# A change to a kernel

A Trainium2 kernel in raw Bass. Each change is traced through the code before it is run; then its result is given, and at the end why.

## The inputs

From the reference program:

~~~python
kernel_name = 'mk_decoder_postln_d1_seqx_r4_54f300'
~~~

The reference program's inputs, by name, type and shape:

~~~text
x: float32 [1, 2048, 256]
ctx_1024: float32 [1, 1601, 256]
L0_attn_wq: float32 [256, 256]
L0_attn_bq: float32 [256]
L0_attn_wk: float32 [256, 256]
L0_attn_bk: float32 [256]
L0_attn_wv: float32 [256, 256]
L0_attn_bv: float32 [256]
L0_attn_wo: float32 [256, 256]
L0_attn_bo: float32 [256]
L0_xattn_learnable_matrix: float32 [256, 256]
L0_ffn_shared_w1: float32 [1024, 256]
L0_ffn_shared_w2: float32 [256, 1024]
L0_ffn_experts_w1: float32 [8, 1024, 256]
L0_ffn_experts_w2: float32 [8, 256, 1024]
L0_ffn_gate_w: float32 [8, 256]
~~~

## The kernel

This version passes the check below. Parts that the changes do not touch are left out, as marked.

~~~python
import numpy as np
import concourse.bass as bass
from concourse import mybir
from contextlib import ExitStack
S = 2048
D = 256
H = 16
DH = D // H
CTX = 1601
HID = 1024
NE = 8
P = 128
DC = D // P
NT = S // P
QB = 512
NQ = S // QB
TPQ = QB // P
HC = HID // P
# ... lines 19 to 21 left out
NX = NE + 1
WE = 2 * DC * HID
WU = NX * WE // H
TB = 2
# ... lines 26 to 31 stand in the diff
MROW = 96
ZROW = SLOTS * DH
NSTACK = 4
# ... lines 35 to 38 left out
VW = 32
# ... lines 40 to 79 left out
def load_stack(sp, qstack, kstack, q_split, k_split, h, slot, signal):
    for s in range(SLOTS):
        for dst, src, half in ((qstack, q_split, s // 2), (kstack, k_split, s % 2)):
            sp.dma_start(dst[s * DH:(s + 1) * DH, slot, :], src[half, bass.ds(h * DH, DH), :]).then_inc(signal, 16)
def entries_before(h, kind, n, last):
    order = RING_OF_LAST if last else RING_OF_HEAD
    return h * NENTRY + (NFIRST + order.index((kind, n)) + 1)
def decoder_layer(nc, x, xT, ctx_n, ctxT, wq, wk, wv, wo, b_qk, bv, bo, lm, w_all, gT, out):
    f32, f16, bf16, u32 = mybir.dt.float32, mybir.dt.float16, mybir.dt.bfloat16, mybir.dt.uint32
    ALU = mybir.AluOpType
    ACT = mybir.ActivationFunctionType
    X = mybir.AxisListType.X
# ... lines 92 to 111 stand in the diff
            attn = two.enter_context(nc.sbuf_tensor("attn", [P, NT, DH + D], f32))
            with ExitStack() as three:
                bo_rows = three.enter_context(nc.sbuf_tensor("bo_rows", [P, D], f32))
                values = three.enter_context(nc.sbuf_tensor("values", [P, H, NT, VW], f32))
                qstack = three.enter_context(nc.sbuf_tensor("qstack", [P, NSTACK, S], f16))
                kstack = three.enter_context(nc.sbuf_tensor("kstack", [P, NSTACK, S], f16))
# ... lines 118 to 120 left out
                project(nc, f32, f16, ALU, ACT, x, xT, ctx_n, ctxT, wq, wk, wv, wo, b_qk, bv, bo, lm, gT,
                        q_split, k_split, sorted_x, res, wo_split, xm, gate_split, bo_rows, ident32, eps_col,
                        attn, values, qstack, kstack, ident16, hide_keys, partial, X)
# ... lines 124 to 131 stand in the diff
    es = ExitStack()
    with es:
        def sb(name, shape, dt):
            return es.enter_context(nc.sbuf_tensor(name, shape, dt))
        def sem(name):
            return es.enter_context(nc.semaphore(name))
        xT_sb = sb("xT_sb", [P, DC, S], f32)
        x_split = sb("x_split", [P, 2, DC, S], f16)
        w_in = sb("w_in", [P, 4, DC, D], f32)
        w_split = sb("w_split", [P, 3, 2, DC, D], f16)
        g_in = sb("g_in", [P, DC, NE], f32)
        lm_sb = sb("lm_sb", [P, DC, D], f32)
        ctxT_sb = sb("ctxT_sb", [P, DC, CTX], f32)
        ctx_sb = sb("ctx_sb", [P, CT, D], f32)
        t_act = sb("t_act", [P, CT, D], f32)
        b_cols = sb("b_cols", [P, 2, DC], f32)
# ... lines 148 to 154 stand in the diff
        tps = [es.enter_context(nc.psum_tensor(f"tps{i}", [P, D], f32)) for i in range(2)]
        mps = es.enter_context(nc.psum_tensor("mps", [P, DC, D], f32))
        xT_in = [sem(f"xT_in{q}") for q in range(NQ)]
        qk_w_in, vo_w_in, small_in, ctx_in, res_in = sem("qk_w_in"), sem("vo_w_in"), sem("small_in"), sem("ctx_in"), sem("res_in")
        first_stack_in, piece_ready, piece_done = sem("first_stack_in"), sem("piece_ready"), sem("piece_done")
        rows_zeroed, rows_stored = sem("rows_zeroed"), sem("rows_stored")
        pool_zeroed, pool_done, stacks_set = sem("pool_zeroed"), sem("pool_done"), sem("stacks_set")
        hi_done, split_done = sem("hi_done"), sem("split_done")
        qk_ready, qk_copied, qk_hi, qk_lo = sem("qk_ready"), sem("qk_copied"), sem("qk_hi"), sem("qk_lo")
        qk_stored = [sem(f"qk_stored{n}") for n in range(4)]
        bias_scaled = sem("bias_scaled")
        v_ready, v_done = sem("v_ready"), sem("v_done")
        t_ready, t_done, m_ready, m_copied = sem("t_ready"), sem("t_done"), sem("m_ready"), sem("m_copied")
        block = es.enter_context(nc.Block())
        @block.sync
        def _(sp):
# ... lines 171 to 186 left out
                    for half in range(2):
                        sp.dma_start((q_split, k_split)[what][half, c * P:(c + 1) * P, q * QB:(q + 1) * QB],
                                     qk16[:, n, half, :]).then_inc(qk_stored[n], 16)
# ... lines 190 to 199 stand in the diff
        def _(act):
            nc.scalar.dma_start(b_cols[:], b_qk).then_inc(small_in, 16)
            nc.scalar.dma_start(g_in[:], gT.rearrange("(c p) n -> p c n", p=P)).then_inc(small_in, 16)
# ... lines 203 to 209 left out
            def first_half_x(q):
                cols = slice(q * QB, (q + 1) * QB)
# ... lines 212 to 226 left out
            nc.scalar.activation(wo_split[:, 0], w_in[:, 3], ACT.Copy).then_inc(hi_done, 1)
            nc.scalar.activation(gate_split[:, 0], g_in[:], ACT.Copy).then_inc(hi_done, 1)
            for t in range(CT):
                n = P if t < CT - 1 else CLAST
                act.wait_ge(t_ready, t + 1)
# ... lines 232 to 238 stand in the diff
            nc.gpsimd.memset(ident16[:], 0.0).then_inc(pool_zeroed, 1)
            nc.gpsimd.memset(hide_keys[:], 0.0).then_inc(pool_zeroed, 1)
            nc.gpsimd.memset(partial[:], NEG * 10.0).then_inc(pool_done, 1)
            pool.wait_ge(pool_zeroed, 4)
            nc.gpsimd.affine_select(out=ident16[:], in_=ident16[:], compare_op=ALU.not_equal, fill=1.0,
                                    base=0, pattern=[[-1, P]], channel_multiplier=1).then_inc(pool_done, 1)
            nc.gpsimd.affine_select(out=hide_keys[:], in_=hide_keys[:], compare_op=ALU.is_ge, fill=NEG,
                                    base=0, pattern=[[-1, P]], channel_multiplier=1).then_inc(pool_done, 1)
            nc.gpsimd.affine_select(out=ident32[:], in_=ident32[:], compare_op=ALU.not_equal, fill=1.0,
                                    base=0, pattern=[[-1, P]], channel_multiplier=1).then_inc(pool_done, 1)
# ... lines 249 to 256 left out
        def _(dve):
            def second_half(lo, hi, whole_, n):
                dve.wait_ge(hi_done, n)
                nc.vector.tensor_tensor(lo, whole_, hi, ALU.subtract).then_inc(split_done, 1)
# ... lines 261 to 265 left out
            for g in range(4 * NQ):
# ... lines 267 to 273 left out
                nc.vector.tensor_tensor(qk16[:, g % 4, 1], qk32[:, g % 2], qk16[:, g % 4, 0],
                                        ALU.subtract).then_inc(qk_lo, 1)
# ... lines 276 to 278 left out
            def take_piece(n):
                dve.wait_ge(piece_ready, n + 1)
                reduce_piece(nc, X, ALU, proj[n % 2], partial, n).then_inc(piece_done, 1)
            for t in range(NT):
                dve.wait_ge(v_ready, t + 1)
                nc.vector.tensor_tensor(values[:, :, t, 0:DH], vps[t % 2][:].rearrange("p (h d) -> p h d", d=DH),
                                        bv_rows[:].rearrange("p (h d) -> p h d", d=DH), ALU.add).then_inc(v_done, 1)
# ... lines 286 to 352 left out
def attend(nc, f32, f16, bf16, ALU, ACT, X, q_split, k_split, w_all, w_split_d, res, bo_rows, ident32, attn, values,
           qstack, kstack, ident16, hide_keys, partial):
    es = ExitStack()
    with es:
        def sb(name, shape, dt):
            return es.enter_context(nc.sbuf_tensor(name, shape, dt))
        def sem(name):
            return es.enter_context(nc.semaphore(name))
# ... lines 361 to 374 left out
        ring = [es.enter_context(nc.psum_tensor(f"ring{i}", [P, QB], f32)) for i in range(NRING)]
# ... lines 376 to 427 left out
        def _(pool):
# ... lines 429 to 436 left out
            nc.gpsimd.affine_select(out=hide_queries[:], in_=hide_queries[:], compare_op=ALU.is_ge, fill=NEG,
                                    base=0, pattern=[[1, P]], channel_multiplier=-1).then_inc(const_done, 1)
            for r in range(P // VW):
                pool.wait_ge(const_zero, 2 + r)
                nc.gpsimd.affine_select(out=fold[:], in_=fold[:], compare_op=ALU.not_equal, fill=1.0,
                                        base=-VW * r, pattern=[[-1, VW]], channel_multiplier=1).then_inc(const_zero, 1)
# ... lines 443 to 457 left out
            for g in range(NQ):
                tiles = slice(g * TPQ, (g + 1) * TPQ)
# ... lines 460 to 468 left out
        def _(act):
            act.wait_ge(const_done, 4)
            for half in range(2):
                for j in range(2):
                    at = (2 * half + j) * QB
# ... lines 474 to 497 left out
        def _(pe):
# ... lines 499 to 512 left out
            def scores_half(h, slot, s, half):
                qb, k0 = QUADS[s]
                pe.wait_ge(exp_done, h * (2 * NQUAD) + (2 * s + half + 1))
                at = 0
# ... lines 517 to 528 left out
            def weigh(h, slot, s, exps):
# ... lines 530 to 537 left out
                for j in range(TPQ):
                    w = half_width[s][j // 2][j % 2]
                    at = j // 2 * 2 * QB + (0 if j % 2 == 0 else half_width[s][j // 2][0])
# ... lines 541 to 583 left out
        def _(dve):
# ... lines 585 to 590 left out
            def norm_block(bank, col, n, qb):
                folded = bank[:, 0:TPQ * VW].rearrange("p (t v) -> p t v", v=VW)
                nc.vector.reciprocal(inv[:, qb], folded[:, :, DH:DH + 1]).then_inc(inv_ready, 1)
                dve.wait_ge(inv_ready, NQ + n)
                nc.vector.tensor_tensor(attn[:, qb * TPQ:(qb + 1) * TPQ, bass.ds(col, DH)], folded[:, :, 0:DH],
                                        inv[:, qb].broadcast_to([P, TPQ, DH]), ALU.mult).then_inc(ring_done, 1)
            nc.vector.memset(inv[:], 1.0).then_inc(inv_ready, NQ)
            for n in range(NEARLY, NPIECE):
                dve.wait_ge(ring_ready, n - NEARLY + 1)
                reduce_piece(nc, X, ALU, ring[n - NEARLY], partial, n).then_inc(ring_done, 1)
# ... lines 601 to 605 left out
            def head(i, j, last):
                h = i + j
                order = RING_OF_LAST if last else RING_OF_HEAD
                for entry, (kind, n) in enumerate(order):
# ... lines 610 to 614 left out
                    if kind == "piece":
                        reduce_piece(nc, X, ALU, bank, partial, n).then_inc(ring_done, 1)
# ... lines 617 to 624 left out
                nc.vector.scalar_tensor_tensor(out=w_out[:, j % 2, 1], in0=w_in[:, j % 2], scalar=WSCALE,
                                               in1=w_out[:, j % 2, 0], op0=ALU.mult, op1=ALU.subtract).then_inc(w_lo, 1)
# ... lines 627 to 629 left out
def address_first(engine, address):
    if not isinstance(address, int):
        engine.to_reg(address)
def turns(engine, head):
    with engine.Fori(0, H // NSTACK - 1) as k:
        for j in range(NSTACK):
# ... lines 636 to 655 stand in the diff
        NI = 3 * NQ
        NM = 2 * NQ
        PADT = NT // 2
# ... lines 659 to 661 left out
        yT = [yT32[:, i].rearrange("p c n -> p (c n)").bitcast(f16).rearrange("p (s c n) -> p s c n", s=2, c=DC)
# ... lines 663 to 668 left out
        shift = sb("shift", [P, 2, TPQ], f32)
        heads = attn[:].rearrange("p t d -> p (t d)")
        def region(first, *shape):
# ... lines 672 to 688 stand in the diff
        chosen = region(at + 2 * NT * NE, 2, NT, NE)
        best = sb("best", [P, 2, NT, 1], f32)
        first = sb("first", [P, NT, 1], f32)
        gap = sb("gap", [P, NT, 1], f32)
        gap_exp = sb("gap_exp", [P, NT, 1], f32)
        den = sb("den", [P, NT, 1], f32)
        before = sb("before", [P, P], f32)
        ones = sb("ones", [P, P], f32)
# ... lines 697 to 702 stand in the diff
        expert_of = sb("expert_of", [P, MAX_TILES], f32)
        xT = mats[:].bitcast(f16).rearrange("p (i s c n) -> p i s c n", i=2, s=2, c=DC)
        hid32 = sb("hid32", [P, 2, QB], f32)
        hid = work[:].bitcast(f16).rearrange("p (i s j n) -> p i s j n", i=2, s=2, j=HC)
        f_stats = sb("f_stats", [P, NT, 6], f32)
        f_mean_var = sb("f_mean_var", [P, NT, 2], f32)
# ... lines 709 to 712 left out
        ops = [es.enter_context(nc.psum_tensor(f"ops{i}", [P, TPQ, D], f32)) for i in range(2)]
        hps = [tps[b // DC][:, b % DC] for b in range(NB)]
        f_tps = [ops[0][:, TPQ // 2 * i:TPQ // 2 * (i + 1)].rearrange("p t d -> p (t d)").rearrange("p (c n) -> p c n", c=DC)
                 for i in range(2)]
# ... lines 717 to 723 stand in the diff
        sd_done, rstd_done, shift_done, ln_done = sem("sd_done"), sem("rstd_done"), sem("shift_done"), sem("ln_done")
# ... lines 725 to 736 stand in the diff
        block = es.enter_context(nc.Block())
        def los(n):
            return n + 1 if n < NQ else n + 1 - NQ
        def shared(n):
            if not isinstance(n, int) or R0 <= n < R1:
                return None
            return n if n < R0 else n - MAX_TILES
        def in_turn(engine, step, first, last, ahead=0):
            start, pairs = R0 + 2, (R1 - ahead - R0 - 2) // 2
            for n in range(first, start):
                step(n, n % 2)
            with engine.Fori(0, pairs) as k:
                for j in range(2):
# ... lines 750 to 757 stand in the diff
            for e in range(NE):
                sp.dma_start(weights[:, :, e * WE:(e + 1) * WE],
                             w_split_d[:, :, e * WE:(e + 1) * WE].rearrange("a p w -> p a w")).then_inc(routed_in, 16)
            for g in range(NT // TPQ):
                sp.wait_ge(scattered[g], 16 * 2 * TPQ)
# ... lines 763 to 784 stand in the diff
            for g in range(EARLY // TPQ):
                sp.wait_ge(early_final, min(TPQ * (g + 1), EARLY - BY_POOL))
                if g == EARLY // TPQ - 1:
# ... lines 788 to 791 left out
            save(EARLY // TPQ)
            sp.wait_ge(stored, 16 * (NT // TPQ))
        @block.gpsimd
        def _(pool):
            for dst, pattern, base in ((downward, [[0, 1], [-1, NE]], NE), (thresholds, [[0, 1], [TW, NT]], 0),
# ... lines 797 to 802 stand in the diff
            nc.gpsimd.memset(ones[:], 1.0).then_inc(consts_ready, 1)
            nc.gpsimd.memset(before[:], 1.0).then_inc(ones_zero, 1)
# ... lines 805 to 827 stand in the diff
                                        ALU.subtract, ALU.mult).then_inc(pool_final, 1)
        @block.scalar
        def _(act):
# ... lines 831 to 836 left out
            def normalise(n):
# ... lines 838 to 841 left out
                nc.scalar.activation(sd[:, n % 2], mean_var[:, n % 2, :, 1], ACT.Sqrt, bias=eps_col[:]).then_inc(sd_done, 1)
# ... lines 843 to 855 left out
            def first_half_x(n, parity):
                act.wait_ge(f_turned, n + 1)
                if not isinstance(n, int) or n >= 2:
                    act.wait_ge(h_ready, n * NB - NB)
                nc.scalar.activation(xT[:, parity, 0], f_tps[parity], ACT.Copy).then_inc(x_hi, 1)
            def activate(n, parity):
                for b in range(NB):
                    act.wait_ge(h_ready, n * NB + (b + 1))
                    if not isinstance(n, int) or n >= 1 or b >= 2:
                        act.wait_ge(hid_lo, n * NB + (b + 1 - 2))
                    nc.scalar.activation(hid32[:, b % 2], hps[b], ACT.Silu, scale=1.0 / WSCALE).then_inc(silu_done, 1)
                    act.wait_ge(silu_done, n * NB + (b + 1))
                    if not isinstance(n, int) or n >= 2:
                        act.wait_ge(y_ready, n - 1)
# ... lines 870 to 885 stand in the diff
                nc.scalar.activation(f_sd[:, first_tile:last_tile], f_mean_var[:, first_tile:last_tile, 1], ACT.Sqrt,
                                     bias=eps_col[:]).then_inc(f_sd_done, 1)
            def last_norm(t, signal):
                nc.scalar.activation(res[:, t], res[:, t], ACT.Identity, bias=f_shift[:, t:t + 1],
                                     scale=f_rstd[:, t:t + 1]).then_inc(signal, 1)
            deviation(0, EARLY)
            act.wait_ge(f_shift_done, 1)
            for t in range(EARLY - BY_POOL):
                last_norm(t, early_final)
            deviation(EARLY, NT)
# ... lines 896 to 899 left out
        def _(pe):
# ... lines 901 to 948 left out
            def turn(n, parity):
                t = shared(n)
                if t is None:
                    pe.wait_ge(rows_in[parity], rows_before(n, parity) + 16)
# ... lines 953 to 964 left out
            def widen(n, parity):
                at = column(n)
                pe.wait_ge(x_lo, n + 1)
                for b in range(NB):
                    if not isinstance(n, int) or n >= 1:
                        pe.wait_ge(silu_done, n * NB + (b + 1 - NB))
                    for j in range(HB):
                        m = 0
                        for k in range(DC):
                            for a, c in products:
                                mm = nc.tensor.matmul(hps[b][:, j * TW:(j + 1) * TW],
                                                      weights[:, a, bass.ds(at + (k * HID + (b * HB + j) * P), P)],
                                                      xT[:, parity, c, k], start=(m == 0), stop=(m == 5))
                                m += 1
                    mm.then_inc(h_ready, 1)
            def narrow(n, parity):
                at = column(n)
                if not isinstance(n, int) or n >= 2:
                    pe.wait_ge(y_done, n - 1)
                for i in range(TB):
                    m = 0
                    for j in range(HC):
                        if i == 0 and j % HB == 0:
                            pe.wait_ge(hid_lo, n * NB + (j // HB + 1))
                        for a, c in products:
                            mm = nc.tensor.matmul(yps[parity][:, i], hid[:, parity, a, j, i * P:(i + 1) * P],
                                                  weights[:, c, bass.ds(at + (WE // 2 + j * D), D)],
                                                  start=(m == 0), stop=(m == 3 * HC - 1))
                            m += 1
                mm.then_inc(y_ready, 1)
            def step(n, parity):
# ... lines 996 to 1005 stand in the diff
            pe.wait_ge(added, NI)
            turn(0, 0)
            turn(1, 1)
            pe.wait_ge(shared_in, 16)
            widen(0, 0)
            rank_tokens()
            in_turn(pe, step, 0, NALL, 2)
        @block.vector
        def _(dve):
            def lo(n):
# ... lines 1016 to 1018 left out
                nc.vector.tensor_tensor(yT[n % 2][:, 1], tps[n % 2][:], yT[n % 2][:, 0], ALU.subtract).then_inc(lo_done, 1)
            def add_residual(n):
# ... lines 1021 to 1025 left out
                nc.vector.tensor_tensor(summed[:, n % 2], ops[n % 2][:], res[:, g * TPQ:(g + 1) * TPQ], ALU.add).then_inc(added, 1)
# ... lines 1027 to 1029 left out
                for t in range(TPQ):
                    nc.vector.bn_stats(stats[:, n % 2, t], summed[:, n % 2, t]).then_inc(stats_done, 1)
                for t in range(TPQ):
                    dve.wait_ge(stats_done, n * TPQ + t + 1)
                    nc.vector.bn_aggr(mean_var[:, n % 2, t], stats[:, n % 2, t]).then_inc(aggr_done, 1)
            def find_scale(n):
                dve.wait_ge(sd_done, n + 1)
                nc.vector.reciprocal(rstd[:, n % 2], sd[:, n % 2]).then_inc(rstd_done, 1)
                dve.wait_ge(rstd_done, n + 1)
                nc.vector.scalar_tensor_tensor(out=shift[:, n % 2], in0=mean_var[:, n % 2, :, 0], scalar=-1.0,
                                               in1=rstd[:, n % 2], op0=ALU.mult, op1=ALU.mult).then_inc(shift_done, 1)
            def choose():
                steps = 0
                def then(instruction):
# ... lines 1044 to 1046 left out
                    dve.wait_ge(chosen_step, steps)
                dve.wait_ge(added, NI)
                dve.wait_ge(consts_ready, CONSTS)
# ... lines 1050 to 1059 left out
            def count_tiles():
                nc.vector.tensor_copy(scan[0][:, PADT:], picked).then_inc(count_step, 1)
                for k in range(4):
                    src, dst = scan[k % 2], scan[(k + 1) % 2]
                    dve.wait_ge(count_step, k + 1)
                    nc.vector.tensor_tensor(dst[:, PADT:], src[:, PADT:], src[:, PADT - 2 ** k:PADT - 2 ** k + NT],
                                            ALU.add).then_inc(count_step, 1)
            def place_tokens():
# ... lines 1068 to 1071 left out
                nc.vector.tensor_reduce(out=tscan[0][:, PADE:], in_=above, axis=X, op=ALU.add).then_inc(place_step, 1)
                for k in range(3):
                    src, dst = tscan[k % 2], tscan[(k + 1) % 2]
                    dve.wait_ge(place_step, 2 + k)
                    nc.vector.tensor_tensor(dst[:, PADE:], src[:, PADE:], src[:, PADE - 2 ** k:PADE - 2 ** k + NE],
                                            ALU.add).then_inc(place_step, 1)
                first_tile = tscan[1][:, PADE - 1:PADE - 1 + NE].rearrange("p (o e) -> p o e", o=1)
                dve.wait_ge(place_step, 5)
                nc.vector.scalar_tensor_tensor(out=place, in0=first_tile.broadcast_to([P, NT, NE]), scalar=float(TW),
                                               in1=rank, op0=ALU.mult, op1=ALU.add).then_inc(place_step, 1)
                dve.wait_ge(place_step, 6)
                for r in range(2):
                    nc.vector.tensor_tensor(chosen[:, r], hot[:, r], place, ALU.mult).then_inc(place_step, 1)
                dve.wait_ge(place_step, 8)
# ... lines 1086 to 1091 stand in the diff
                end_tile = tscan[1][:, PADE:].rearrange("p (o e) -> p o e", o=1)
                nc.vector.tensor_tensor(past[:], tile_no[:].broadcast_to([P, MAX_TILES, NE]),
                                        end_tile.broadcast_to([P, MAX_TILES, NE]), ALU.is_ge).then_inc(columns_step, 1)
                dve.wait_ge(columns_step, 1)
                nc.vector.tensor_reduce(out=expert_of[:], in_=past[:], axis=X, op=ALU.add).then_inc(columns_step, 1)
                dve.wait_ge(columns_step, 2)
                nc.vector.tensor_scalar(column_of[:], expert_of[:], NE - 1.0, float(WE), ALU.min, ALU.mult).then_inc(columns_ready, 1)
            def find_gates():
# ... lines 1100 to 1109 stand in the diff
                dve.wait_ge(product, n + 1)
                if n < NM:
                    add_residual(n)
# ... lines 1113 to 1119 left out
            def second_half_x(n, parity):
                dve.wait_ge(x_hi, n + 1)
                nc.vector.tensor_tensor(xT[:, parity, 1], f_tps[parity], xT[:, parity, 0], ALU.subtract).then_inc(x_lo, 1)
            def second_halves(n, parity):
                for b in range(NB):
                    chunks = slice(b * HB, (b + 1) * HB)
# ... lines 1126 to 1138 stand in the diff
                    nc.vector.tensor_scalar(held[:, tiles], yps[parity], 1.0 / WSCALE, None, ALU.mult).then_inc(y_done, 1)
                    return
                if t < HEAD:
                    dve.wait_ge(scattered[t * TB // TPQ], 16 * 2 * TPQ)
                nc.vector.scalar_tensor_tensor(out=res[:, tiles], in0=yps[parity], scalar=1.0 / WSCALE, in1=res[:, tiles],
                                               op0=ALU.mult, op1=ALU.add).then_inc(y_done, 1)
            def release():
                for g in range(HELD * TB // TPQ):
# ... lines 1147 to 1167 stand in the diff
                nc.vector.reciprocal(f_rstd[:, tiles], f_sd[:, tiles]).then_inc(f_rstd_done, 1)
# ... lines 1169 to 1207 stand in the diff
                nc.vector.tensor_scalar(res[:, t], res[:, t], f_mean_var[:, t, 0:1], f_rstd[:, t:t + 1],
                                        ALU.subtract, ALU.mult).then_inc(dve_final, 1)
def kernel(**inputs):
# ... lines 1211 to 1214 left out
    def lay_out(w1, w2):
        first = w1.reshape(NX, HID, DC, P).transpose(3, 0, 2, 1).reshape(P, NX, WE // 2)
        second = w2.reshape(NX, D, HC, P).transpose(3, 0, 2, 1).reshape(P, NX, WE // 2)
        return np.concatenate([first, second], axis=2).reshape(P, NX * WE)
# ... lines 1219 to 1239 left out
~~~

## The check

Each version is built for the chip and then run in the instruction-level simulator with its race detector on. The run must end, and the outputs must be finite and agree with the reference within bounds. A version can fail by a data race, a semaphore race, a deadlock, NaN or inf, wrong values, a read of memory that it has not written, or a refusal by the build. The simulator fills memory that was never written with NaN and refuses most reads of bytes that still belong to an earlier tile.

## Change 1, to the kernel above

~~~diff
--- before.py
+++ after.py
@@ -26,6 +26,8 @@
 TW = TB * P
 MAX_TILES = 2 * S // TW + NE - 1
 NSLOT = MAX_TILES * TW
+ROW = D + 4
+BEST_SLOT, TOKEN, GATE, GATE_DIFF = range(D, ROW)
 NEG = -1.0e30
 WSCALE = 256.0
 SLOTS = 4
@@ -92,20 +94,20 @@
     q_split = nc.dram_tensor("q_split", (2, D, S), f16).ap()
     k_split = nc.dram_tensor("k_split", (2, D, S), f16).ap()
     w_split_d = nc.dram_tensor("w_split_d", (2, P, NX * WE), f16).ap()
-    sorted_x = nc.dram_tensor("sorted_x", (NSLOT, D), f32).ap()
-    sorted_y = nc.dram_tensor("sorted_y", (NSLOT, D), f32).ap()
+    sorted_x = nc.dram_tensor("sorted_x", (NSLOT, ROW), f32).ap()
+    by_token = nc.dram_tensor("by_token", (3 * S + 1, D), f32).ap()
     whole = ExitStack()
     with whole:
         def keep(name, shape, dt):
             return whole.enter_context(nc.sbuf_tensor(name, shape, dt))
-        res = keep("res", [P, NT, D], f32)
+        rows = keep("rows", [P, NT, ROW], f32)
+        res = rows[:, :, 0:D]
         mats = keep("mats", [P, 2 * DC * D], f32)
         wo_split = mats[:, 0:DC * D].bitcast(f16).rearrange("p (s c n) -> p s c n", s=2, c=DC)
         xm = mats[:, DC * D:].rearrange("p (c n) -> p c n", c=DC)
         gate_split = keep("gate_split", [P, 2, DC, NE], f16)
         ident32 = keep("ident32", [P, P], f32)
         eps_col = keep("eps_col", [P, 1], f32)
-        weight_of = keep("weight_of", [P, NT, 2], f32)
         slot_of = keep("slot_of", [P, 2, NT], u32)
         column_of = keep("column_of", [P, MAX_TILES], u32)
         with ExitStack() as two:
@@ -124,8 +126,8 @@
                 attend(nc, f32, f16, bf16, ALU, ACT, X, q_split, k_split, w_all, w_split_d, res, bo_rows, ident32,
                        attn, values, qstack, kstack, ident16, hide_keys, partial)
             weights = two.enter_context(nc.sbuf_tensor("weights", [P, 2, NX * WE], f16))
-            finish(nc, f32, f16, u32, ALU, ACT, X, res, attn, mats, wo_split, xm, gate_split, ident32, eps_col, w_split_d,
-                   weights, weight_of, slot_of, column_of, sorted_x, sorted_y, out)
+            finish(nc, f32, f16, u32, ALU, ACT, X, rows, res, attn, mats, wo_split, xm, gate_split, ident32, eps_col, w_split_d,
+                   weights, slot_of, column_of, sorted_x, by_token, out)
 def project(nc, f32, f16, ALU, ACT, x, xT, ctx_n, ctxT, wq, wk, wv, wo, b_qk, bv, bo, lm, gT,
             q_split, k_split, sorted_x, res, wo_split, xm, gate_split, bo_rows, ident32, eps_col,
             attn, values, qstack, kstack, ident16, hide_keys, partial, X):
@@ -148,7 +150,7 @@
         bq_scaled = sb("bq_scaled", [P, DC], f32)
         bv_rows = sb("bv_rows", [P, D], f32)
         qk32 = sb("qk32", [P, 2, QB], f32)
-        zero_rows = sb("zero_rows", [P, 1, D], f32)
+        no_token = sb("no_token", [P, 1, ROW], f32)
         qk16 = sb("qk16", [P, 4, 2, QB], f16)
         proj = [es.enter_context(nc.psum_tensor(f"proj{i}", [P, QB], f32)) for i in range(2)]
         vps = [es.enter_context(nc.psum_tensor(f"vps{i}", [P, D], f32)) for i in range(2)]
@@ -190,10 +192,10 @@
             for n in range(4):
                 sp.wait_ge(qk_stored[n], 16 * 2 * NQ)
             load_stack(sp, qstack, kstack, q_split, k_split, 0, 0, first_stack_in)
-            sp.dma_start(res[:], x.rearrange("(t p) d -> p t d", p=P)).then_inc(res_in, 16)
-            sp.wait_ge(rows_zeroed, 1)
+            sp.dma_start(res, x.rearrange("(t p) d -> p t d", p=P)).then_inc(res_in, 16)
+            sp.wait_ge(rows_zeroed, 2)
             sp.dma_start(sorted_x.rearrange("(t p) d -> p t d", p=P),
-                         zero_rows[:].broadcast_to([P, NSLOT // P, D])).then_inc(rows_stored, 16)
+                         no_token[:].broadcast_to([P, NSLOT // P, ROW])).then_inc(rows_stored, 16)
             sp.wait_ge(rows_stored, 16)
             sp.wait_ge(res_in, 16)
         @block.scalar
@@ -232,7 +234,9 @@
                 nc.scalar.activation(t_act[0:n, t], tps[t % 2][0:n], ACT.Gelu).then_inc(t_done, 1)
         @block.gpsimd
         def _(pool):
-            nc.gpsimd.memset(zero_rows[:], 0.0).then_inc(rows_zeroed, 1)
+            nc.gpsimd.memset(no_token[:], 0.0).then_inc(rows_zeroed, 1)
+            pool.wait_ge(rows_zeroed, 1)
+            nc.gpsimd.memset(no_token[:, :, TOKEN:TOKEN + 1], 2.0 * S).then_inc(rows_zeroed, 1)
             nc.gpsimd.memset(ident32[:], 0.0).then_inc(pool_zeroed, 1)
             nc.gpsimd.memset(eps_col[:], EPS).then_inc(pool_done, 1)
             nc.gpsimd.memset(values[:, :, :, DH:VW], 0.0).then_inc(pool_zeroed, 1)
@@ -636,20 +640,21 @@
             head(k * NSTACK, j, False)
     for j in range(NSTACK):
         head(H - NSTACK, j, j == NSTACK - 1)
-def finish(nc, f32, f16, u32, ALU, ACT, X, res, attn, mats, wo_split, xm, gate_split, ident32, eps_col, w_split_d,
-           weights, weight_of, slot_of, column_of, sorted_x, sorted_y, out):
+def finish(nc, f32, f16, u32, ALU, ACT, X, rows, res, attn, mats, wo_split, xm, gate_split, ident32, eps_col, w_split_d,
+           weights, slot_of, column_of, sorted_x, by_token, out):
     es = ExitStack()
     with es:
         def sb(name, shape, dt):
             return es.enter_context(nc.sbuf_tensor(name, shape, dt))
         def sem(name):
             return es.enter_context(nc.semaphore(name))
-        HEAD = 5
+        HEAD = 6
         R0, R1 = HEAD, HEAD + MAX_TILES
         NALL = S // TW + MAX_TILES
         HB = QB // TW
         NB = HC // HB
         NG = 4
+        NC = S // TW
         HELD = TPQ // TB
         EARLY = NT - TPQ
         BY_POOL = 3
@@ -672,17 +677,18 @@
             names = "abcd"[:len(shape)]
             return heads[:, first:first + int(np.prod(shape))].rearrange(
                 f"p ({' '.join(names)}) -> p {' '.join(names)}", **dict(zip(names[1:], shape[1:])))
-        gathered = region(0, NG, 2, D)
+        returned = region(0, NG, 2, TB, D)
         held = region(0, HELD * TB, D)
-        x_rows = region(NG * 2 * D, 2, TB, D)
-        y_rows = region(NG * 2 * D + 2 * TB * D, 2, TB, D)
+        XR, YR = 2 * NG * TB * D // 2, 2 * NG * TB * D // 2 + 2 * TB * ROW
+        x_rows = region(XR, 2, TB, ROW)
+        y_rows = region(YR, 2, TB, D)
         at = HELD * TB * D
         logits = region(at, NT, NE)
         key = region(at + NT * NE, NT, NE)
         hot = region(at + 2 * NT * NE, 2, NT, NE)
         picked = region(at + 4 * NT * NE, NT, NE)
         scan = [region(at + 5 * NT * NE + i * (PADT + NT) * NE, PADT + NT, NE) for i in range(2)]
-        at = NG * 2 * D + 2 * TB * D
+        at = YR
         rest = region(at, NT, NE)
         above = region(at, NE, NT)
         place = region(at + NT * NE, NT, NE)
@@ -697,6 +703,11 @@
         downward = sb("downward", [P, 1, NE], f32)
         thresholds = sb("thresholds", [P, 1, NT], f32)
         tile_no = sb("tile_no", [P, MAX_TILES, 1], f32)
+        own_slot = sb("own_slot", [P, MAX_TILES, TB], f32)
+        second = sb("second", [P, 2, TB], f32)
+        extra = sb("extra", [P, 2, TB], f32)
+        gate = sb("gate", [P, 2, TB, 1], f32)
+        dest = sb("dest", [P, 2, TB], u32)
         tscan = [sb(f"tscan{i}", [P, PADE + NE], f32) for i in range(2)]
         slot32 = sb("slot32", [P, 2, NT], f32)
         past = sb("past", [P, MAX_TILES, NE], f32)
@@ -717,7 +728,7 @@
         yps = [ops[1][:, TPQ // 2 * i:TPQ // 2 * (i + 1)] for i in range(2)]
         rank = ops[1][:, TPQ // 2, 0:NT * NE].rearrange("p (t e) -> p t e", e=NE)
         total = ops[1][:, TPQ // 2, NT * NE:NT * NE + NE].rearrange("p (e o) -> p e o", o=1)
-        CONSTS = 9
+        CONSTS = 11
         shared_in, routed_in = sem("shared_in"), sem("routed_in")
         turned, hi_done, lo_done = sem("turned"), sem("hi_done"), sem("lo_done")
         product, added, stats_done, aggr_done = sem("product"), sem("added"), sem("stats_done"), sem("aggr_done")
@@ -725,12 +736,14 @@
         ones_zero, consts_ready = sem("ones_zero"), sem("consts_ready")
         chosen_step, count_step, counts_ready, place_step = sem("chosen_step"), sem("count_step"), sem("counts_ready"), sem("place_step")
         slots_ready, columns_step, columns_ready = sem("slots_ready"), sem("columns_step"), sem("columns_ready")
+        found_step = sem("found_step")
         gap_found, gap_exp_done, gates_step = sem("gap_found"), sem("gap_exp_done"), sem("gates_step")
-        scattered, gathered_in = [sem(f"scattered{g}") for g in range(NT // TPQ)], [sem(f"gathered_in{g}") for g in range(NG)]
+        scattered, returned_in = [sem(f"scattered{g}") for g in range(NT // TPQ)], [sem(f"returned_in{g}") for g in range(NG)]
         rows_in, rows_out = [sem(f"rows_in{i}") for i in range(2)], [sem(f"rows_out{i}") for i in range(2)]
         f_turned, x_hi, x_lo = sem("f_turned"), sem("x_hi"), sem("x_lo")
         h_ready, silu_done, hid_hi, hid_lo = sem("h_ready"), sem("silu_done"), sem("hid_hi"), sem("hid_lo")
-        y_ready, y_done, released, combined = sem("y_ready"), sem("y_done"), sem("released"), sem("combined")
+        y_ready, y_done, released, pair_added, half_combined, combined = (
+            sem("y_ready"), sem("y_done"), sem("released"), sem("pair_added"), sem("half_combined"), sem("combined"))
         f_stats_done, f_aggr_done, f_sd_done, f_rstd_done, f_shift_done = (
             sem("f_stats_done"), sem("f_aggr_done"), sem("f_sd_done"), sem("f_rstd_done"), sem("f_shift_done"))
         early_final, pool_final, late_final, dve_final, stored = sem("early_final"), sem("pool_final"), sem("late_final"), sem("dve_final"), sem("stored")
@@ -750,8 +763,8 @@
                     step(k * 2 + (start + j), (start + j) % 2)
             for n in range(start + 2 * pairs, last):
                 step(n, n % 2)
-        def rows_before(n, parity):
-            return (n - R0 - (n - R0) % 2) * 8 if isinstance(n, int) else (n - (R0 + (parity - R0) % 2)) * 8
+        def rows_before(n, parity, per=16):
+            return (n - R0 - (n - R0) % 2) * (per // 2) if isinstance(n, int) else (n - (R0 + (parity - R0) % 2)) * (per // 2)
         @block.sync
         def _(sp):
             sp.dma_start(weights[:, :, NE * WE:], w_split_d[:, :, NE * WE:].rearrange("a p w -> p a w")).then_inc(shared_in, 16)
@@ -763,22 +776,25 @@
             def load(n, parity):
                 sp.dma_start(x_rows[:, parity],
                              sorted_x[bass.ds((n - R0) * TW, TW), :].rearrange("(t p) d -> p t d", p=P)).then_inc(rows_in[parity], 16)
-            def store(n, parity):
-                address_first(sp, (n - R0) * TW * D * 4)
-                sp.wait_ge(y_done, n + 1)
-                sp.dma_start(sorted_y[bass.ds((n - R0) * TW, TW), :].rearrange("(t p) d -> p t d", p=P),
-                             y_rows[:, parity]).then_inc(rows_out[parity], 16)
             for n in (R0, R0 + 1):
                 load(n, n % 2)
             def both(n, parity):
                 if not isinstance(n, int) or n + 2 < R1:
-                    address_first(sp, (n + 2 - R0) * TW * D * 4)
+                    address_first(sp, (n + 2 - R0) * TW * ROW * 4)
                     sp.wait_ge(f_turned, n + 1)
+                    sp.wait_ge(found_step, (n - R0) * 4 + 4)
                     load(n + 2, parity)
-                if not isinstance(n, int) or n > R0:
-                    store(n - 1, 1 - parity)
             in_turn(sp, both, R0, R1, 2)
-            store(R1 - 1, (R1 - 1) % 2)
+            for i in range(2):
+                sp.wait_ge(rows_out[i], 16 * TB * len(range(R0 + (i - R0) % 2, R1, 2)))
+            sp.wait_ge(released, HELD * TB)
+            for c in range(NC):
+                if c >= NG:
+                    sp.wait_ge(combined, c - NG + 1)
+                for r in range(2):
+                    sp.dma_start(returned[:, c % NG, r],
+                                 by_token[r * S + c * TW:r * S + (c + 1) * TW, :].rearrange("(t p) d -> p t d", p=P)
+                                 ).then_inc(returned_in[c % NG], 16)
             def save(g):
                 tiles = slice(g * TPQ, (g + 1) * TPQ)
                 sp.dma_start(out[g * QB:(g + 1) * QB, :].rearrange("(t p) d -> p t d", p=P), res[:, tiles]).then_inc(stored, 16)
@@ -797,6 +813,10 @@
                                        (tile_no, [[1, MAX_TILES], [0, 1]], 0)):
                 nc.gpsimd.iota(dst[:], pattern=pattern, base=base, channel_multiplier=0,
                                allow_small_or_imprecise_dtypes=True).then_inc(consts_ready, 1)
+            nc.gpsimd.iota(own_slot[:], pattern=[[TW, MAX_TILES], [P, TB]], base=0, channel_multiplier=1,
+                           allow_small_or_imprecise_dtypes=True).then_inc(consts_ready, 1)
+            nc.gpsimd.iota(rows[:, :, TOKEN:TOKEN + 1], pattern=[[P, NT], [0, 1]], base=0, channel_multiplier=1,
+                           allow_small_or_imprecise_dtypes=True).then_inc(consts_ready, 1)
             pool.wait_ge(turned, NQ)
             for dst in (*scan, *tscan):
                 nc.gpsimd.memset(dst[:] if dst in tscan else dst, 0.0).then_inc(consts_ready, 1)
@@ -805,23 +825,25 @@
             pool.wait_ge(ones_zero, 1)
             nc.gpsimd.affine_select(out=before[:], in_=before[:], compare_op=ALU.is_gt, fill=0.0,
                                     base=0, pattern=[[1, P]], channel_multiplier=-1).then_inc(consts_ready, 1)
-            pool.wait_ge(slots_ready, 1)
+            pool.wait_ge(slots_ready, 2)
+            pool.wait_ge(gates_step, 4)
             pool.wait_ge(ln_done, NM)
             for t in range(NT):
                 for r in range(2):
                     nc.gpsimd.indirect_dma_start(
                         out=sorted_x, out_offset=bass.IndirectOffsetOnAxis(ap=slot_of[:, r, t:t + 1], axis=0),
-                        in_=res[:, t], in_offset=None).then_inc(scattered[t // TPQ], 16)
-            for i in range(2):
-                pool.wait_ge(rows_out[i], 16 * len(range(R0 + (i - R0) % 2, R1, 2)))
-            pool.wait_ge(released, HELD * TB)
-            for t in range(NT):
-                if t >= NG:
-                    pool.wait_ge(combined, 2 * (t - NG + 1))
-                for r in range(2):
+                        in_=rows[:, t], in_offset=None).then_inc(scattered[t // TPQ], 16)
+            def give_back(n, parity):
+                pool.wait_ge(y_done, n + 1)
+                for i in range(TB):
                     nc.gpsimd.indirect_dma_start(
-                        out=gathered[:, t % NG, r], out_offset=None, in_=sorted_y,
-                        in_offset=bass.IndirectOffsetOnAxis(ap=slot_of[:, r, t:t + 1], axis=0)).then_inc(gathered_in[t % NG], 16)
+                        out=by_token, out_offset=bass.IndirectOffsetOnAxis(ap=dest[:, parity, i:i + 1], axis=0),
+                        in_=y_rows[:, parity, i], in_offset=None).then_inc(rows_out[parity], 16)
+            in_turn(pool, give_back, R0, R1)
+            for c in range(0, NC, 2):
+                pool.wait_ge(returned_in[c % NG], 32 * (c // NG + 1))
+                nc.gpsimd.tensor_tensor(returned[:, c % NG, 0], returned[:, c % NG, 0], returned[:, c % NG, 1],
+                                        ALU.add).then_inc(pair_added, 1)
             pool.wait_ge(f_shift_done, 1)
             for t in range(EARLY - BY_POOL, EARLY):
                 nc.gpsimd.tensor_scalar(res[:, t], res[:, t], f_mean_var[:, t, 0:1], f_rstd[:, t:t + 1],
@@ -870,16 +892,15 @@
                     nc.scalar.activation(hid[:, parity, 0, b * HB:(b + 1) * HB], hid32[:, b % 2].rearrange("p (j n) -> p j n", n=TW),
                                          ACT.Copy).then_inc(hid_hi, 1)
             def step(n, parity):
+                if not isinstance(n, int) or n + 1 < NALL:
+                    activate(n + 1, 1 - parity)
                 if not isinstance(n, int) or n + 2 < NALL:
                     first_half_x(n + 2, parity)
-                if not isinstance(n, int) or n + 1 < NALL:
-                    activate(n + 1, 1 - parity)
-                if isinstance(n, int) and n == 2:
-                    act.wait_ge(gap_found, 1)
-                    nc.scalar.activation(gap_exp[:], gap[:], ACT.Exp).then_inc(gap_exp_done, 1)
             first_half_x(0, 0)
             first_half_x(1, 1)
             activate(0, 0)
+            act.wait_ge(gap_found, 1)
+            nc.scalar.activation(gap_exp[:], gap[:], ACT.Exp).then_inc(gap_exp_done, 1)
             in_turn(act, step, 0, NALL)
             def deviation(first_tile, last_tile):
                 act.wait_ge(f_aggr_done, last_tile)
@@ -996,10 +1017,10 @@
                 if isinstance(n, int) and n + 1 == R0:
                     pe.wait_ge(routed_in, 16 * NE)
                     pe.wait_ge(columns_ready, 1)
+                if not isinstance(n, int) or n + 1 < NALL:
+                    widen(n + 1, 1 - parity)
                 if not isinstance(n, int) or n + 2 < NALL:
                     turn(n + 2, parity)
-                if not isinstance(n, int) or n + 1 < NALL:
-                    widen(n + 1, 1 - parity)
                 if isinstance(n, int) and n == 1:
                     pe.wait_ge(place_step, 6)
                 narrow(n, parity)
@@ -1086,6 +1107,7 @@
                 nc.vector.tensor_reduce(out=slot32[:], in_=chosen, axis=X, op=ALU.add).then_inc(place_step, 1)
                 dve.wait_ge(place_step, 9)
                 nc.vector.tensor_copy(slot_of[:], slot32[:]).then_inc(slots_ready, 1)
+                nc.vector.tensor_copy(rows[:, :, BEST_SLOT], slot32[:, 0]).then_inc(slots_ready, 1)
             def find_gap():
                 nc.vector.tensor_tensor(gap[:], best[:, 1], best[:, 0], ALU.subtract).then_inc(gap_found, 1)
             def find_columns():
@@ -1100,10 +1122,12 @@
                 dve.wait_ge(gap_exp_done, 1)
                 nc.vector.tensor_scalar(den[:], gap_exp[:], 1.0, WSCALE, ALU.add, ALU.mult).then_inc(gates_step, 1)
                 dve.wait_ge(gates_step, 1)
-                nc.vector.reciprocal(weight_of[:, :, 0:1], den[:]).then_inc(gates_step, 1)
+                nc.vector.reciprocal(rows[:, :, GATE:GATE + 1], den[:]).then_inc(gates_step, 1)
                 dve.wait_ge(gates_step, 2)
-                nc.vector.tensor_tensor(weight_of[:, :, 1:2], weight_of[:, :, 0:1], gap_exp[:], ALU.mult).then_inc(gates_step, 1)
+                nc.vector.tensor_tensor(den[:], rows[:, :, GATE:GATE + 1], gap_exp[:], ALU.mult).then_inc(gates_step, 1)
                 dve.wait_ge(gates_step, 3)
+                nc.vector.tensor_tensor(rows[:, :, GATE_DIFF:GATE_DIFF + 1], den[:], rows[:, :, GATE:GATE + 1],
+                                        ALU.subtract).then_inc(gates_step, 1)
             lo(0)
             lo(1)
             for n in range(NI):
@@ -1126,13 +1150,28 @@
                     dve.wait_ge(hid_hi, n * NB + (b + 1))
                     nc.vector.tensor_tensor(hid[:, parity, 1, chunks], hid32[:, b % 2].rearrange("p (j n) -> p j n", n=TW),
                                             hid[:, parity, 0, chunks], ALU.subtract).then_inc(hid_lo, 1)
+            def find_rows(n, parity):
+                steps = (n - R0) * 4
+                if not isinstance(n, int) or n >= R0 + 2:
+                    dve.wait_ge(rows_out[parity], rows_before(n, parity, 16 * TB))
+                nc.vector.tensor_tensor(second[:, parity], x_rows[:, parity, :, BEST_SLOT],
+                                        own_slot[:, bass.ds(n - R0, 1)].rearrange("p o t -> p (o t)"),
+                                        ALU.not_equal).then_inc(found_step, 1)
+                dve.wait_ge(found_step, steps + 1)
+                nc.vector.scalar_tensor_tensor(out=dest[:, parity], in0=second[:, parity], scalar=float(S),
+                                               in1=x_rows[:, parity, :, TOKEN], op0=ALU.mult, op1=ALU.add).then_inc(found_step, 1)
+                nc.vector.tensor_tensor(extra[:, parity], second[:, parity], x_rows[:, parity, :, GATE_DIFF],
+                                        ALU.mult).then_inc(found_step, 1)
+                dve.wait_ge(found_step, steps + 3)
+                nc.vector.tensor_tensor(gate[:, parity, :, 0], extra[:, parity], x_rows[:, parity, :, GATE],
+                                        ALU.add).then_inc(found_step, 1)
             def take(n, parity):
                 t = shared(n)
                 dve.wait_ge(y_ready, n + 1)
                 if t is None:
-                    if not isinstance(n, int) or n >= R0 + 2:
-                        dve.wait_ge(rows_out[parity], rows_before(n, parity))
-                    nc.vector.tensor_copy(y_rows[:, parity], yps[parity]).then_inc(y_done, 1)
+                    dve.wait_ge(found_step, (n - R0) * 4 + 4)
+                    nc.vector.tensor_tensor(y_rows[:, parity], yps[parity], gate[:, parity].broadcast_to([P, TB, D]),
+                                            ALU.mult).then_inc(y_done, 1)
                     return
                 tiles = slice(t * TB, (t + 1) * TB)
                 if t < HELD:
@@ -1147,21 +1186,29 @@
                     dve.wait_ge(scattered[g], 16 * 2 * TPQ)
                 dve.wait_ge(y_done, HELD)
                 nc.vector.tensor_tensor(res[:, 0:HELD * TB], res[:, 0:HELD * TB], held, ALU.add).then_inc(released, HELD * TB)
-            def combine(t):
-                dve.wait_ge(gathered_in[t % NG], 32 * (t // NG + 1))
-                if t < HELD * TB:
+            def combine(c):
+                tiles = slice(c * TB, (c + 1) * TB)
+                if c % 2 == 0:
+                    dve.wait_ge(pair_added, c // 2 + 1)
+                    parts = (0,)
+                else:
+                    dve.wait_ge(returned_in[c % NG], 32 * (c // NG + 1))
+                    parts = (1, 0)
+                if c < HELD:
                     dve.wait_ge(released, HELD * TB)
                 else:
-                    dve.wait_ge(y_done, t // TB + 1 if t < HEAD * TB else t // TB + MAX_TILES + 1)
-                for r in range(2):
-                    if r:
-                        dve.wait_ge(combined, 2 * t + 1)
-                    nc.vector.scalar_tensor_tensor(out=res[:, t], in0=gathered[:, t % NG, r], scalar=weight_of[:, t, r:r + 1],
-                                                   in1=res[:, t], op0=ALU.mult, op1=ALU.add).then_inc(combined, 1)
-                dve.wait_ge(combined, 2 * t + 2)
-                nc.vector.bn_stats(f_stats[:, t], res[:, t]).then_inc(f_stats_done, 1)
-                dve.wait_ge(f_stats_done, t + 1)
-                nc.vector.bn_aggr(f_mean_var[:, t], f_stats[:, t]).then_inc(f_aggr_done, 1)
+                    dve.wait_ge(y_done, c + 1 if c < HEAD else c + MAX_TILES + 1)
+                for r in parts:
+                    if r == 0 and len(parts) == 2:
+                        dve.wait_ge(half_combined, c // 2 + 1)
+                    nc.vector.tensor_tensor(res[:, tiles], res[:, tiles], returned[:, c % NG, r],
+                                            ALU.add).then_inc(half_combined if r else combined, 1)
+                dve.wait_ge(combined, c + 1)
+                for t in range(c * TB, (c + 1) * TB):
+                    nc.vector.bn_stats(f_stats[:, t], res[:, t]).then_inc(f_stats_done, 1)
+                for t in range(c * TB, (c + 1) * TB):
+                    dve.wait_ge(f_stats_done, t + 1)
+                    nc.vector.bn_aggr(f_mean_var[:, t], f_stats[:, t]).then_inc(f_aggr_done, 1)
             def last_scale(part, first_tile, last_tile):
                 tiles = slice(first_tile, last_tile)
                 dve.wait_ge(f_sd_done, part)
@@ -1169,39 +1216,42 @@
                 dve.wait_ge(f_rstd_done, part)
                 nc.vector.scalar_tensor_tensor(out=f_shift[:, tiles], in0=f_mean_var[:, tiles, 0], scalar=-1.0,
                                                in1=f_rstd[:, tiles], op0=ALU.mult, op1=ALU.mult).then_inc(f_shift_done, 1)
-            combined_in = {R1: (0, 1), R1 + 1: (2, 3, 4, 5, 6, 7)}
             def step(n, parity):
+                if not isinstance(n, int) or n + 1 < NALL:
+                    second_halves(n + 1, 1 - parity)
+                if not isinstance(n, int) or R0 <= n + 1 < R1:
+                    find_rows(n + 1, 1 - parity)
                 if not isinstance(n, int) or n + 2 < NALL:
                     second_half_x(n + 2, parity)
-                if not isinstance(n, int) or n + 1 < NALL:
-                    second_halves(n + 1, 1 - parity)
                 if not isinstance(n, int):
                     take(n, parity)
                     return
+                if n == NALL - 2:
+                    combine(0)
+                    combine(1)
                 if n == NALL - 1:
-                    for t in range(8, EARLY):
-                        combine(t)
+                    combine(4)
+                    combine(5)
                     last_scale(1, 0, EARLY)
-                    for t in range(EARLY, NT - TB):
-                        combine(t)
+                    combine(6)
                 take(n, parity)
                 if n == 1:
-                    find_gap()
                     find_columns()
                 if n == 3:
-                    find_gates()
                     release()
-                for t in combined_in.get(n, ()):
-                    combine(t)
+                if n == NALL - 2:
+                    combine(2)
+                    combine(3)
             second_half_x(0, 0)
             second_half_x(1, 1)
             choose()
+            find_gap()
             count_tiles()
             second_halves(0, 0)
             place_tokens()
+            find_gates()
             in_turn(dve, step, 0, NALL)
-            for t in range(NT - TB, NT):
-                combine(t)
+            combine(NC - 1)
             last_scale(2, EARLY, NT)
             dve.wait_ge(f_shift_done, 2)
             for t in range(EARLY + TPQ // 2, NT):
~~~

### Trace

1. The hunks, in order.
   - Constants: `ROW = 260`, with columns `BEST_SLOT..GATE_DIFF = 256..259`.
   - DRAM: `sorted_x` becomes 5888 x 260. `by_token` (6145 x 256) replaces `sorted_y`.
   - SBUF: `rows` [P,16,260] with `res` as its first 256 columns. `weight_of` goes.
   - Project: `no_token` replaces `zero_rows`, and `rows_zeroed` reaches 2.
   - Finish: `HEAD = 6`, `NC = 8`, and `returned`, `x_rows`, `y_rows` are laid out anew in `attn`.
   - Small tiles `own_slot`, `second`, `extra`, `gate`, `dest`; `CONSTS = 11`; new semaphores.
   - SP: `store` goes, a `found_step` wait is added, and linear reloads of `by_token` are added.
   - Pool: two iotas, wider scatters, `give_back`, pair adds.
   - ACT and PE: order swaps inside `step`; the gap exp comes earlier.
   - DVE: gates come earlier; `find_rows`, a scaled `take`, and a new `combine`.

2. Sizes. MAX_TILES = 23, R0 = 6, R1 = 29, NALL = 31. `heads` holds 16*272 = 4352 floats. `returned` takes 0..4096, `x_rows` 2048..3088, `y_rows` 3088..4112. `scan` ends at 1664+2*192 = 2048, which is XR. `chosen` ends at 3600. All of it fits. SBUF growth is a few hundred bytes, and the total cannot be formed from the printed lines.

3. Constants. Is 11 right? The iota loop gives 3, scan and tscan 4, ones 1, before 1: nine. `own_slot` and `TOKEN` make 11. DVE waits `consts_ready, CONSTS` in `choose`, and Pool's scatter waits `slots_ready, 2`, so the TOKEN iota is finished before the DMA reads it, through DVE.

4. Are all 260 columns written before the scatter? Columns 0..255 come under `ln_done, NM`. BEST_SLOT is the second `slots_ready`. GATE and GATE_DIFF are gates_step 2 and 4, and Pool waits `gates_step, 4`. The `den` rewrite follows `wait_ge(gates_step, 2)`, when the reciprocal has read it. Column 257 is disjoint from the residual columns in use elsewhere.

5. Padding rows. `no_token` is zeroed, `rows_zeroed` 1 is awaited, then TOKEN gets 4096; SP waits 2. A padding slot has BEST_SLOT 0. Slot 0 always holds a token, since tiles are packed from the first expert that has any. So `second` = 1 and dest = 2048+4096 = 6144, the last of 6145 rows. Its gate is 0, so the row written is zero.

6. Could the shared row 6144 matter? Up to 1792 padding slots write it, some within one DMA and some from the two DMAs of one `give_back`, with no wait between them. The Trainium skill's DMA page says repeated indices in one scatter leave one writer's data. Every value is zero, and the reload ends at row S + 2048 - 1 = 4095, so no reader sees that row. A detector comparing actual destination addresses of unordered scatters could still object. This stays as residual risk.

7. Real tokens. TOKEN = t*128+p matches `(t p)`. `own_slot` = n*256+i*128+p matches the load `"(t p) d -> p t d"`. A best row goes to token, a second row to 2048+token, so rows 0..4095 are each written once. gate = GATE, or GATE+(second-GATE); den carries WSCALE. The values agree with the old weighting.

8. `find_rows` reads `x_rows` with no `rows_in` wait. Is it ordered? `second_halves(n+1)` just before it waits `hid_hi`. That follows h_ready, then x_lo, then f_turned of the same tile, and the PE turn waited `rows_in`. The chain closes it.

9. Reuse of these buffers. At n = 8, `find_rows` waits rows_out[0] for (8-6)*16 = 32, the two DMAs of tile 6. At n = 9 parity 1 gives (9-7)*16 = 32; at 28 it is 22*16 = 352, eleven tiles. `take` comes later on DVE, so `y_rows`, `dest` and `gate` are free. SP loads n+2 after f_turned n+1 and found_step (n-6)*4+4, so both readers of that `x_rows` half are done. Inside a tile found_step +1 orders `second`, +3 orders `extra`, and `take` waits +4. The incrementer is DVE alone, strict FIFO.

10. Loop bounds. DVE and Pool: 10 pairs, n = 8..27, then 28 on; `find_rows(n+1)` covers 9..28 there, and 6..8 before. SP: 9 pairs, 8..25, then 26 loads tile 28. The last rows_out waits are 32*12 and 32*11.

11. Do the swaps deadlock? PE step n: `widen(n+1)` needs x_lo n+2 from DVE step n-1 and silu_done of tile n from ACT step n-1. `turn(n+2)` needs found_step of tile n, also DVE step n-1, whose rows_out wait needs only `take(n-2)`. ACT `activate(n+1)` needs narrow(n-1), issued at PE step n-1. No cycle. `turn` writes the f_tps bank whose x_lo `widen(n+1)` already implies.

12. Prologue. `find_gap` follows `choose`; the end of its `then` helper waits `chosen_step`. ACT finishes `activate(0)` only after the first two subtractions of `second_halves(0)`, which precedes `find_gates`; the exp needs `gap_found`, issued earlier. Scatter does not depend on the step loop. `take` at t = 2..5 waits scattered 1,1,2,2; t = 6,7 come after the routed loads, which waited all four.

13. Return path. `returned` overlaps `held`, `x_rows` and `y_rows`; SP waits both rows_out totals and `released, 4` first. Slot 0 reloads for c = 4 after combined 1, c = 7 after combined 4. Pool adds c = 0,2,4,6 at returned_in 32,32,64,64, and the even `combine` waits pair_added 1..4. Odd ones wait half_combined 1..4 between the two adds. DVE order is 0,1 | 2,3 | 4,5,6 | 7. c = 6 wants y_done 30, given by take(29); c = 7 wants 31. `last_scale(1, 0, 12)` follows tiles 8..11.

14. Operands. The Pool add is SBUF only. `take` has one PSUM input. The u32 `dest` is written through a float op, as `column_of` is. `turn`'s slicing of `x_rows` is in lines left out.

15. Weighing: no ordering or count fault is found. The riskiest new access is the `by_token` scatter and its reload. `sp.wait_ge(rows_out[i], 16 * TB * len(...))` closes the reload; the duplicated dump row is the remaining doubt, and would show as a data race. The forecast is a pass.

Verdict before the run: it passes the check (chance of passing: 73 in 100).

### Result

The version failed with a data race.

~~~text
RaceCondition: Single-core race (core 0)
WRITE(by_token) without proper synchronization with prior op WRITE(by_token) that updates rows_out1 to 176, but this WRITE only waited on rows_out1 >= 160. Both are SDMA packets (numbered per (queue, engine) ring, over the whole run, in the order their producers registered them): prior is packet #54 on SWDGE queue 0 (qPoolDynamic) engine 15; current is packets on SWDGE queue 0 (qPoolDynamic) engines 0,1,2,3,4,5,6,7,8,9,10,11,12,13,14,15 (#55 on engine 0): one is a single packet on engine 15 and the other is sprayed over several engines, of which that one is not known to move, alone, the bytes  [cut]
Prior Instruction I-6197 :  PL DMACopy out=[dt.float32@by_token_set:[[256, 6145], [1, 256]]] in=[dt.float32@attn_set+3600:[[4352, 128], [1, 256]], dt.uint32@dest_set+2:[[4, 128], [1, 1]], R[Pool_last_index_6195]] queue=qPoolDynamic mode=Copy oob_is_err=True cce_op=AluOpType.bypass single_packet=False ant_dge_precooked=False  update:S[rows_out1]+=16
Current Instruction I-6200 :  PL DMACopy out=[dt.float32@by_token_set:[[256, 6145], [1, 256]]] in=[dt.float32@attn_set+3856:[[4352, 128], [1, 256]], dt.uint32@dest_set+3:[[4, 128], [1, 1]], R[Pool_last_index_6198]] queue=qPoolDynamic mode=Copy oob_is_err=True cce_op=AluOpType.bypass single_packet=False ant_dge_precooked=False  update:S[rows_out1]+=16
~~~

## Trying a fix

Step 6 found it: every padding slot names row 6144. Offsets 3600 and 3856 with `dest` +2 and +3 are tile 17's two scatters; the first brings `rows_out1` to 176, while `find_rows` waited 160. Each padding slot needs its own row, also across tiles and within one DMA.

~~~diff
--- before.py
+++ after.py
@@ -96,5 +96,5 @@
     w_split_d = nc.dram_tensor("w_split_d", (2, P, NX * WE), f16).ap()
     sorted_x = nc.dram_tensor("sorted_x", (NSLOT, ROW), f32).ap()
-    by_token = nc.dram_tensor("by_token", (3 * S + 1, D), f32).ap()
+    by_token = nc.dram_tensor("by_token", (3 * S + NSLOT, D), f32).ap()
     whole = ExitStack()
     with whole:
@@ -152,4 +152,5 @@
         qk32 = sb("qk32", [P, 2, QB], f32)
         no_token = sb("no_token", [P, 1, ROW], f32)
+        pad_token = sb("pad_token", [P, NSLOT // P, 2], f32)
         qk16 = sb("qk16", [P, 4, 2, QB], f16)
         proj = [es.enter_context(nc.psum_tensor(f"proj{i}", [P, QB], f32)) for i in range(2)]
@@ -198,4 +199,7 @@
                          no_token[:].broadcast_to([P, NSLOT // P, ROW])).then_inc(rows_stored, 16)
             sp.wait_ge(rows_stored, 16)
+            sp.dma_start(sorted_x[:, BEST_SLOT:TOKEN + 1].rearrange("(t p) d -> p t d", p=P),
+                         pad_token[:]).then_inc(rows_stored, 16)
+            sp.wait_ge(rows_stored, 32)
             sp.wait_ge(res_in, 16)
         @block.scalar
@@ -236,6 +240,6 @@
         def _(pool):
             nc.gpsimd.memset(no_token[:], 0.0).then_inc(rows_zeroed, 1)
-            pool.wait_ge(rows_zeroed, 1)
-            nc.gpsimd.memset(no_token[:, :, TOKEN:TOKEN + 1], 2.0 * S).then_inc(rows_zeroed, 1)
+            nc.gpsimd.iota(pad_token[:], pattern=[[P, NSLOT // P], [0, 2]], base=2 * S, channel_multiplier=1,
+                           allow_small_or_imprecise_dtypes=True).then_inc(rows_zeroed, 1)
             nc.gpsimd.memset(ident32[:], 0.0).then_inc(pool_zeroed, 1)
             nc.gpsimd.memset(eps_col[:], EPS).then_inc(pool_done, 1)
~~~

Padding slot s now carries 4096+s in BEST_SLOT and TOKEN, so `second` is 1 and `dest` is 6144+s, at most 12031 of 12032 rows. All destinations differ, and the gate stays 0. `rows_zeroed` still reaches 2, and `rows_stored` orders the two stores. The tile adds 368 bytes per partition in the crowded project phase. That total and faults hidden behind the first race are the remaining risks; a pass is likelier. Chance of passing: 76 in 100.

The patched version passed the check.

The pass confirms that unique padding destinations clear the race, and that the project phase has room for `pad_token`; the patched version was not run on a chip. It cures the fault: no two slots name the same row of `by_token`, and no wait is added to `give_back`, so its two scatters may still be in flight together. It costs 5887 more rows in `by_token` and a second store with its own wait on `rows_stored`.

## Why change 1 failed

The check asks that two writes of the same DRAM bytes be ordered, whatever they carry; the message names two that are not. The Trainium skill's DMA page agrees that two DMAs on one queue are not ordered by it, so a completion wait or separate rows must keep them apart. Before the change `store` wrote each tile to its own rows of `sorted_y`, padding included, so no two stores could meet.

On a chip only the checker's objection remains: the page says one writer's data stays, each is zero, and the reload ends at row 4095.

The trace in hindsight. Step 6 found the place: "the two DMAs of one `give_back`, with no wait between them". It then let the harmless values weigh: "Every value is zero", "no reader sees that row". The check fails on unordered writes whatever they carry, and step 15's "no ordering or count fault is found" sets aside what step 6 had found.

Step 6's "Up to 1792 padding slots" is also loose: 5888 - 4096 is exactly 1792 on every input. If each of 8 experts left at most 128 in its last tile, that is at most 1024, and the other 768 or more fill at least three empty tiles. So some tile has padding in both halves, and its two scatters must both write row 6144. That arithmetic turns "could still object" into a certain overlap.

The collision can also reach across the last two tiles, 27 and 28, since `step(28)` calls no `find_rows`, whose wait would cover tile 27's scatters. A wait between the two scatters of one tile would therefore not have been enough; the patched version's separate rows cover both cases. The counts of steps 5 and 7 hold.

To carry over. When a scatter sends all padding to one dump row, ask whether two scatters with no completion wait between them can both hit it. Identical values and an unread row spare the result on the chip but not a check for unordered writes.
